# A change to a kernel

A Trainium2 kernel in Tile for eight cores. Each change is traced through the code before it is run; then its result is given, and at the end why.

## The inputs

From the reference program:

~~~python
kernel_name = 'mk_xattn_ffn_d1_seqx_r4_246e97'
~~~

The reference program's inputs, by name, type and shape, before any split over the cores:

~~~text
x: bfloat16 [2, 1024, 256]
ctx_1024: bfloat16 [2, 77, 256]
L0_xattn_Wq: bfloat16 [256, 256]
L0_xattn_bq: bfloat16 [256]
L0_xattn_Wk: bfloat16 [256, 256]
L0_xattn_bk: bfloat16 [256]
L0_ffn_Wr: bfloat16 [256, 8]
L0_ffn_W1: bfloat16 [8, 256, 1024]
L0_ffn_b1: bfloat16 [8, 1024]
L0_ffn_W2: bfloat16 [8, 1024, 256]
L0_ffn_b2: bfloat16 [8, 256]
~~~

## The kernel

This version passes the check below.

~~~python
from concourse import mybir
import concourse.bass as bass
from concourse.libnrt import PhysicalAddress, logical_to_physical_core_id
from concourse.replica_groups import get_dma_mask_from_physical
BF = mybir.dt.bfloat16
F32 = mybir.dt.float32
I16 = mybir.dt.int16
I32 = mybir.dt.int32
U32 = mybir.dt.uint32
PE_, ACT_, DVE_ = mybir.EngineType.PE, mybir.EngineType.Activation, mybir.EngineType.DVE
ALU = mybir.AluOpType
ACTF = mybir.ActivationFunctionType
AX = mybir.AxisListType
NC8 = ("core_a", "core_b", "hbm")
L = 77
C = 96
E = 8
def input_shard_spec():
    return {"x": (None, NC8, None)}
def kernel(tc, ins, outs):
    nc = tc.nc
    x, ctx = ins["x"], ins["ctx_1024"]
    Wq, bq, Wk, bk = (ins["L0_xattn_" + n] for n in ("Wq", "bq", "Wk", "bk"))
    Wr, W1, b1, W2, b2 = (ins["L0_ffn_" + n] for n in ("Wr", "W1", "b1", "W2", "b2"))
    out = outs[0]
    V, S, G, T = nc.vector, nc.scalar, nc.gpsimd, nc.tensor
    groups = [list(range(8))]
    with (
        tc.sbuf_pool(name="sb", bufs=1) as sb,
        tc.psum_pool(name="psy", bufs=1) as psy,
        tc.psum_pool(name="ps", bufs=6) as ps,
    ):
        cnt = [0]
        def sbt(shape, dt, name):
            return sb.tile(shape, dt, name=name)
        def pst(shape, dt=F32):
            cnt[0] += 1
            return ps.tile(shape, dt, tag="ps", name=f"ps{cnt[0]}")
        def scopy(o, i):
            S.activation(o, i, ACTF.Copy)
        ms = tc.manual_schedule()
        ms.__enter__()
        xt = sbt([128, 2, 256], BF, "xt")
        ct = sbt([L, 2, 256], BF, "ct")
        wq = sbt([128, 2, 256], BF, "wq")
        wk = sbt([128, 2, 256], BF, "wk")
        wr = sbt([128, 2, 8], BF, "wr")
        rqk = sbt([4, 128], BF, "rqk")
        rb1 = sbt([64, 128], BF, "rb1")
        b2r = sbt([8, 256], BF, "b2r")
        w1 = sbt([128, E, 2, 1024], BF, "w1")
        w2 = sbt([128, E, 8, 256], BF, "w2")
        S.preload_act_table_set("natural_log_exp_and_others")
        nc.sync.dma_start(out=xt[:], in_=x.rearrange("b t d -> t b d"))
        nc.scalar.dma_start(out=wk[:], in_=Wk.rearrange("(k p) d -> p k d", p=128))
        nc.sync.dma_start(out=wq[:], in_=Wq.rearrange("(k p) d -> p k d", p=128))
        nc.scalar.dma_start(out=ct[:], in_=ctx.rearrange("b t d -> t b d"))
        nc.sync.dma_start(out=rqk[0:2, :], in_=bq.rearrange("(k p) -> k p", p=128))
        nc.scalar.dma_start(out=rqk[2:4, :], in_=bk.rearrange("(k p) -> k p", p=128))
        for e in range(E):
            nc.sync.dma_start(out=w1[:, e], in_=W1[e].rearrange("(k p) f -> p k f", p=128))
            nc.sync.dma_start(out=w2[:, e], in_=W2[e].rearrange("(k p) d -> p k d", p=128))
            if e == 1:
                nc.sync.dma_start(out=b2r[:], in_=b2[:, :])
        pid = nc.sync.partition_id()
        ident = sbt([128, 128], BF, "ident")
        ones = sbt([128, 128], BF, "ones")
        zeros = sbt([128, 128], BF, "zeros")
        pw = sbt([128, 2], F32, "pw")
        mean_w = sbt([128, 128], BF, "mean_w")
        eights = sbt([128, 128], BF, "eights")
        w8f = sbt([128, 8], F32, "w8f")
        w8r = sbt([1, 8], BF, "w8r")
        upper8 = sbt([128, 128], BF, "upper8")
        slot = sbt([128, E, C], I16, "slot")
        slotc = sbt([128, E], F32, "slotc")
        wrc = sbt([128, 2, 8], F32, "wrc")
        wrh = sbt([128, 2, 2, 9], BF, "wrh")
        V.memset(ones[:], 1.0)
        V.memset(zeros[:], 0.0)
        V.memset(pw[:], 1e-5)
        V.memset(mean_w[:], 1.0 / 256)
        V.memset(eights[:], 8.0)
        V.memset(wrh[:, 0, :, 8:9], -1.0 / 256)
        V.memset(wrh[:, 1, :, 8:9], 0.0)
        G.affine_select(out=ident[:], in_=ones[:], compare_op=ALU.is_equal, fill=0.0,
                        base=0, pattern=[[-1, 128]], channel_multiplier=1)
        nc.gpsimd.dma_start(out=wr[:], in_=Wr.rearrange("(k p) e -> p k e", p=128))
        nc.gpsimd.dma_start(out=rb1[:], in_=b1.rearrange("e (k p) -> (e k) p", p=128))
        G.iota(w8f[:], pattern=[[-1, 8]], base=8, channel_multiplier=0,
               allow_small_or_imprecise_dtypes=True)
        G.tensor_copy(w8r[:], w8f[0:1, :])
        G.affine_select(out=upper8[:], in_=eights[:], compare_op=ALU.is_gt, fill=0.0,
                        base=0, pattern=[[1, 128]], channel_multiplier=-1)
        def warm(n):
            pw_ = pst([128, 64])
            for _ in range(n):
                T.matmul(pw_[:], ones[:], ones[:, 0:64], start=True, stop=True)
        fall = [sbt([128, 8, 256], BF, f"fall{b}") for b in range(2)]
        st = sbt([128, 2, 6], F32, "st")
        mv = sbt([128, 2, 2], F32, "mv")
        ve = sbt([128, 2], F32, "ve")
        r1 = sbt([128, 2], F32, "r1")
        xn = sbt([128, 2, 256], BF, "xn")
        xT = sbt([128, 2, 2, 128], BF, "xT")
        A = sbt([128, 2, 256], BF, "A")
        ctxT = sbt([128, 2, 2, L], BF, "ctxT")
        bqk = sbt([128, 4], BF, "bqk")
        b1c = sbt([128, 64], BF, "b1c")
        uv = sbt([128, 4], F32, "uv")
        vb = sbt([128, 2, 128], BF, "vb")
        M = sbt([128, 2, 2, L], BF, "M")
        xnT = sbt([128, 2, 2, 128], BF, "xnT")
        warm(36)
        for b in range(2):
            V.bn_stats(st[:, b], xt[:, b])
        for b in range(2):
            V.bn_aggr(mv[:, b], st[:, b])
        S.activation(ve[:], mv[:, :, 1], ACTF.Ln, bias=pw[:, 0:1])
        S.activation(r1[:], ve[:], ACTF.Exp, scale=-0.5)
        px = pst([128, 2, 2, 128], BF)
        for b in range(2):
            for k in range(2):
                T.transpose(px[:, b, k, :], xt[:, b, k * 128:(k + 1) * 128], ident[:])
        for b in range(2):
            V.tensor_scalar(xn[:, b], xt[:, b], mv[:, b, 0:1], r1[:, b:b + 1], ALU.subtract, ALU.mult)
        scopy(xT[:], px[:])
        warm(10)
        pas = [None, None]
        for m in (1, 0):
            pas[m] = pst([128, 256])
            for k in range(2):
                T.matmul(pas[m][:], wk[:, k, m * 128:(m + 1) * 128], wq[:, k, :], start=(k == 0), stop=(k == 1))
        V.tensor_scalar(A[:, 1, :], pas[1][:], 1.0 / 32, None, ALU.mult)
        S.activation(A[:, 0, :], pas[0][:], ACTF.Copy, scale=1.0 / 32)
        pr = pst([128, 4], BF)
        T.transpose(pr[:], rqk[:], ident[:4, :4])
        pc = pst([128, 2, 2, L + 1], BF)
        for k in range(2):
            for b in range(2):
                T.transpose(pc[:, k, b, 0:L], ct[:, b, k * 128:(k + 1) * 128], ident[:L, :L])
        pwr = pst([128, 8])
        for k in range(2):
            T.matmul(pwr[:], mean_w[:], wr[:, k, :], start=(k == 0), stop=(k == 1))
        V.tensor_copy(bqk[:], pr[:])
        V.tensor_copy(ctxT[:], pc[:, :, :, 0:L])
        pxn = pst([128, 2, 2, 128], BF)
        for b in range(2):
            for k in range(2):
                T.transpose(pxn[:, b, k, :], xn[:, b, k * 128:(k + 1) * 128], ident[:])
        V.tensor_copy(xnT[:], pxn[:])
        puv = pst([128, 4])
        for m in range(2):
            for k in range(2):
                T.matmul(puv[:, m:m + 1], wk[:, k, m * 128:(m + 1) * 128], bqk[:, k:k + 1], start=(k == 0), stop=(k == 1))
        for m in range(2):
            for k in range(2):
                T.matmul(puv[:, 2 + m:3 + m], wq[:, k, m * 128:(m + 1) * 128], bqk[:, 2 + k:3 + k], start=(k == 0), stop=(k == 1))
        V.tensor_scalar(uv[:], puv[:], 1.0 / 32, None, ALU.mult)
        G.tensor_copy(vb[:], uv[:, 0:2].unsqueeze(2).to_broadcast([128, 2, 128]))
        warm(4)
        pms = [pst([128, 2, L]) for _ in range(2)]
        for m in range(2):
            for k in (1, 0):
                T.matmul(pms[m][:], A[:, k, m * 128:(m + 1) * 128], ctxT[:, k, :, :], start=(k == 1), stop=(k == 0))
        S.activation(M[:, 0], pms[0][:], ACTF.Identity, bias=uv[:, 2:3])
        V.tensor_scalar(M[:, 1], pms[1][:], uv[:, 3:4], None, ALU.add)
        V.tensor_tensor(wrc[:], wr[:], pwr[:].unsqueeze(1).to_broadcast([128, 2, 8]), ALU.subtract)
        V.tensor_copy(wrh[:, 0, :, 0:8], wrc[:])
        V.tensor_tensor(wrh[:, 1, :, 0:8], wrc[:], wrh[:, 0, :, 0:8], ALU.subtract)
        G.iota(slot[:], pattern=[[-1, E], [8, C]], base=8, channel_multiplier=0)
        G.iota(slotc[:], pattern=[[-1, E]], base=8, channel_multiplier=8,
               allow_small_or_imprecise_dtypes=True)
        warm(10)
        psc = pst([128, 2, L])
        for b in range(2):
            for k in range(2):
                T.matmul(psc[:, b], xnT[:, b, k, :], M[:, k, b, :], start=(k == 0), stop=False)
            for k in range(2):
                T.matmul(psc[:, b], vb[:, k, :], ctxT[:, k, b, :], start=False, stop=(k == 1))
        g = sbt([L, 2, 2, 9], BF, "g")
        pg = pst([L, 2, 9])
        for b in range(2):
            for i in range(4):
                k, h_ = i // 2, i % 2
                T.matmul(pg[:, b, :], ctxT[:, k, b, :], wrh[:, h_, k, :], start=(i == 0), stop=(i == 3))
        nmx = sbt([128, 2], F32, "nmx")
        Pe = sbt([128, 2, L], F32, "Pe")
        P = sbt([128, 2, L], BF, "P")
        sm = sbt([128, 2], F32, "sm")
        rs = sbt([128, 2], F32, "rs")
        PT = sbt([L, 2, 128], BF, "PT")
        V.tensor_reduce(nmx[:], psc[:], AX.X, ALU.max, negate=True)
        V.tensor_copy(g[:, 0], pg[:])
        V.tensor_tensor(g[:, 1], pg[:], g[:, 0], ALU.subtract)
        for b in range(2):
            S.activation(Pe[:, b], psc[:, b], ACTF.Exp, bias=nmx[:, b:b + 1], accum_out=sm[:, b:b + 1])
        pys = [psy.tile([128, 256], F32, name=f"py{b}") for b in range(2)]
        for b in range(2):
            T.matmul(pys[b][:], ident[:], xt[:, b], start=True, stop=False, skip_group_check=True)
        plg = pst([128, 2, 9])
        T.matmul(plg[:], zeros[:], ones[:, 0:18], start=True, stop=False, skip_group_check=True)
        for b in range(2):
            for i in range(4):
                k, h_ = i // 2, i % 2
                T.matmul(plg[:, b], xT[:, b, k, :], wrh[:, h_, k, :], start=False, stop=False, skip_group_check=True)
        warm(18)
        V.reciprocal(rs[:], sm[:])
        V.tensor_tensor(P[:], Pe[:], rs[:].unsqueeze(2).to_broadcast([128, 2, L]), ALU.mult)
        ppt = pst([L, 2, 128], BF)
        for b in range(2):
            T.transpose(ppt[:, b], P[:, b], ident[:])
        V.tensor_copy(PT[:], ppt[:])
        warm(6)
        for b in range(2):
            for h_ in range(2):
                T.matmul(plg[:, b], PT[:, b], g[:, h_, b, :], start=False, stop=(h_ == 1), skip_group_check=True)
        for b in range(2):
            T.matmul(pys[b][:], PT[:, b], ct[:, b, :], start=False, stop=False, skip_group_check=True)
        warm(20)
        lm = sbt([128, 2], F32, "lm")
        lmn = sbt([128, 2], F32, "lmn")
        ew = sbt([128, 2, 8], F32, "ew")
        code = sbt([128, 2], F32, "code")
        oh = sbt([128, 2, 8], BF, "oh")
        ohr = sbt([128, 2, 8], F32, "ohr")
        pos = sbt([128, 2], F32, "pos")
        nmu = sbt([128, 2], F32, "nmu")
        mu = sbt([128, 2], F32, "mu")
        nmr = sbt([128, 1], F32, "nmr")
        lg = sbt([128, 2, 8], F32, "lg")
        sq = sbt([128, 256], F32, "sq")
        ssq = sbt([128, 2], F32, "ssq")
        ve2 = sbt([128, 2], F32, "ve2")
        r2 = sbt([128, 2], F32, "r2")
        h = sbt([128, 2, 256], BF, "h")
        nb2 = sbt([128, 2], F32, "nb2")
        el = sbt([128, 2, 8], F32, "el")
        pe = sbt([128, 2], F32, "pe")
        pmx = sbt([128, 2], F32, "pmx")
        ohg = sbt([128, 2, 8], BF, "ohg")
        Sm = sbt([128, 2, E, C], BF, "Sm")
        r8 = sbt([128, 2], F32, "r8")
        dg = sbt([128, 3, 2, 128], BF, "dg")
        posr = sbt([C, 2, 128], F32, "posr")
        gater = sbt([C, 2, 128], F32, "gater")
        V.tensor_copy(nmu[:], plg[:, :, 8])
        V.tensor_reduce(lm[:], plg[:, :, 0:8], AX.X, ALU.max)
        for b in range(2):
            S.activation(sq[:], pys[b][:], ACTF.Square, bias=nmu[:, b:b + 1], accum_out=ssq[:, b:b + 1])
        for b in range(2):
            V.scalar_tensor_tensor(ew[:, b], plg[:, b, 0:8], lm[:, b:b + 1], w8f[:], ALU.is_equal, ALU.mult)
        V.tensor_reduce(code[:], ew[:], AX.X, ALU.max)
        V.tensor_tensor(oh[:], w8f[:].unsqueeze(1).to_broadcast([128, 2, 8]),
                        code[:].unsqueeze(2).to_broadcast([128, 2, 8]), ALU.is_equal)
        V.tensor_scalar(mu[:], nmu[:], -1.0, None, ALU.mult)
        V.tensor_scalar(lmn[:], lm[:], -1.0, None, ALU.mult)
        V.tensor_copy(lg[:], plg[:, :, 0:8])
        S.activation(ve2[:], ssq[:], ACTF.Ln, bias=pw[:, 0:1], scale=1.0 / 256)
        S.activation(r2[:], ve2[:], ACTF.Exp, scale=-0.5)
        prk = pst([128, 2, 8])
        T.matmul(prk[:], zeros[:], ones[:, 0:16], start=True, stop=False, skip_group_check=True)
        for b in range(2):
            T.matmul(prk[:, b], ones[0:1, :], w8r[:], start=False, stop=False, skip_group_check=True)
        T.matmul(prk[:, 1], eights[:], oh[:, 0], start=False, stop=False, skip_group_check=True)
        for b in range(2):
            T.matmul(prk[:, b], upper8[:], oh[:, b], start=False, stop=True, skip_group_check=True)
        warm(16)
        prb = pst([128, 64], BF)
        T.transpose(prb[:], rb1[:], ident[:64, :64])
        pcnt = pst([128, 8])
        for b in range(2):
            T.matmul(pcnt[:], ones[:], oh[:, b], start=(b == 0), stop=(b == 1))
        warm(14)
        for b in range(2):
            V.tensor_tensor_reduce(ohr[:, b], oh[:, b], prk[:, b], 1.0, 0.0, ALU.mult, ALU.add, pos[:, b:b + 1])
        G.tensor_tensor(nmr[:], nmu[:, 1:2], r2[:, 1:2], ALU.mult)
        G.tensor_tensor(nb2[:], lmn[:], r2[:], ALU.mult)
        def build_s(hf):
            for b in range(2):
                V.tensor_scalar(Sm[:, b, hf * 4:hf * 4 + 4], slot[:, hf * 4:hf * 4 + 4], pos[:, b:b + 1], None, ALU.is_equal)
        build_s(0)
        G.tensor_tensor(r8[:], pos[:], code[:], ALU.subtract)
        for b in range(2):
            G.tensor_scalar(dg[:, 0, b], ident[:], r8[:, b:b + 1], None, ALU.mult)
            G.tensor_scalar(dg[:, 1, b], ident[:], code[:, b:b + 1], None, ALU.mult)
        S.activation(h[:, 1], pys[1][:], ACTF.Identity, bias=nmr[:], scale=r2[:, 1:2])
        V.tensor_scalar(h[:, 0], pys[0][:], mu[:, 0:1], r2[:, 0:1], ALU.subtract, ALU.mult)
        build_s(1)
        for b in range(2):
            S.activation(el[:, b], lg[:, b], ACTF.Exp, bias=nb2[:, b:b + 1], scale=r2[:, b:b + 1],
                         accum_out=pe[:, b:b + 1])
        V.tensor_copy(b1c[:], prb[:])
        key = sbt([128, 8], F32, "key")
        m8 = sbt([128, 8], F32, "m8")
        i8 = sbt([128, 8], U32, "i8")
        ef = sbt([128, 2], F32, "ef")
        kB = sbt([128, 1], F32, "kB")
        sel = sbt([128, 1], F32, "sel")
        dif = sbt([128, 1], F32, "dif")
        d2 = sbt([128, 1], F32, "d2")
        mB = sbt([128, 1], F32, "mB")
        ovd = sbt([128, 2], F32, "ovd")
        ovi = sbt([128, 2], I32, "ovi")
        ovn = sbt([128, 2], I32, "ovn")
        hs = sbt([128, 2, E, C], BF, "hs")
        pds = {}
        for hf in range(2):
            for k in range(2):
                pd = pst([128, 4, C])
                pds[hf, k] = pd
                for b in range(2):
                    T.matmul(pd[:], h[:, b, k * 128:(k + 1) * 128], Sm[:, b, hf * 4:hf * 4 + 4, :],
                             start=(b == 0), stop=(b == 1))
        V.tensor_copy(hs[:, 0, 0:4, :], pds[0, 0][:])
        scopy(hs[:, 1, 0:4, :], pds[0, 1][:])
        V.scalar_tensor_tensor(key[:], pcnt[:], 8.0, w8f[:], ALU.mult, ALU.add)
        V.max(m8[:], key[:])
        V.max_index(i8[:], m8[:], key[:])
        G.tensor_copy(ef[:], i8[:, 0:2])
        V.tensor_scalar(kB[:], m8[:, 0:1], float(8 * C), None, ALU.subtract)
        V.tensor_tensor(sel[:], kB[:], m8[:, 1:2], ALU.is_gt)
        V.tensor_tensor(mB[:], kB[:], m8[:, 1:2], ALU.max)
        G.tensor_scalar(ovd[:], ef[:], float(8 * C), None, ALU.subtract)
        G.tensor_tensor(dif[:], ef[:, 0:1], ef[:, 1:2], ALU.subtract)
        G.tensor_scalar(d2[:], dif[:], float(8 * C), sel[:, 0:1], ALU.subtract, ALU.mult)
        G.tensor_scalar(dif[:], dif[:], sel[:, 0:1], None, ALU.mult)
        G.tensor_tensor(ovd[:, 1:2], ovd[:, 1:2], d2[:], ALU.add)
        G.tensor_tensor(ef[:, 1:2], ef[:, 1:2], dif[:], ALU.add)
        G.tensor_copy(ovi[:], ef[:])
        G.tensor_copy(ovn[:, 0:1], m8[:, 0:1])
        G.tensor_copy(ovn[:, 1:2], mB[:])
        STs = sbt([C, E, 2, 128], BF, "STs")
        ohT = sbt([8, 2, 128], BF, "ohT")
        def rows_of(i0, i1, dst, copy):
            pb = pst([C, 2, 128])
            for i in range(i0, i1):
                T.matmul(pb[:], ones[:, 0:C], dg[:, i], start=(i == i0), stop=(i == i1 - 1))
            copy(dst[:], pb[:])
        def build_st(e):
            V.scalar_tensor_tensor(STs[:, e], posr[:], slotc[0:C, e:e + 1], gater[:], ALU.is_equal, ALU.mult)
        def b2_prep():
            po_ = pst([8, 2, 128], BF)
            for b in range(2):
                T.transpose(po_[:, b, :], ohg[:, b], ident[:])
            V.tensor_copy(ohT[:], po_[:])
        def b2_term():
            for b in range(2):
                T.matmul(pys[b][:], ohT[:, b, :], b2r[:], start=False, stop=False, skip_group_check=True)
        gls = {}
        osb = {}
        def mm1(e):
            gl = sb.tile([128, 8, C], BF, tag="gl", bufs=4, name=f"gl{e}")
            gls[e] = gl
            for hf in range(2):
                p1 = pst([128, 4, C])
                for j in range(4):
                    ft = hf * 4 + j
                    for k in range(2):
                        T.matmul(p1[:, j], w1[:, e, k, ft * 128:(ft + 1) * 128], hs[:, k, e, :],
                                 start=(k == 0), stop=(k == 1))
                z = sb.tile([128, 4, C], BF, tag="z", bufs=4, name=f"z{e}{hf}")
                V.tensor_tensor(z[:], p1[:], b1c[:, e * 8 + hf * 4:e * 8 + hf * 4 + 4].unsqueeze(2).to_broadcast([128, 4, C]), ALU.add)
                S.activation(gl[:, hf * 4:hf * 4 + 4], z[:], ACTF.Gelu)
        def mm2(e):
            p2 = pst([C, 256])
            for ft in range(8):
                T.matmul(p2[:], gls[e][:, ft], w2[:, e, ft, :], start=(ft == 0), stop=(ft == 7))
            o = sb.tile([C, 256], BF, tag="o", bufs=4, name=f"o{e}")
            osb[e] = o
            scopy(o[:], p2[:])
        def comb(e):
            for b in range(2):
                T.matmul(pys[b][:], STs[:, e, b, :], osb[e][:], start=False, stop=(e == E - 1),
                         skip_group_check=True)
        mm1(0)
        V.reciprocal(pmx[:], pe[:])
        V.tensor_copy(hs[:, 0, 4:8, :], pds[1, 0][:])
        scopy(hs[:, 1, 4:8, :], pds[1, 1][:])
        mm1(1)
        for b in range(2):
            G.tensor_scalar(ohg[:, b], oh[:, b], pmx[:, b:b + 1], None, ALU.mult)
            G.tensor_scalar(dg[:, 2, b], ident[:], pmx[:, b:b + 1], None, ALU.mult)
        mm1(2)
        mm2(0)
        rows_of(0, 2, posr, V.tensor_copy)
        rows_of(2, 3, gater, V.tensor_copy)
        mm2(1)
        build_st(0)
        mm1(3)
        b2_prep()
        mm2(2)
        build_st(1)
        comb(0)
        for e in range(3, E):
            if e + 1 < E:
                mm1(e + 1)
            build_st(e - 1)
            if e == 5:
                b2_term()
            if e + 1 < E:
                mm2(e)
            comb(e - 2)
        build_st(E - 1)
        p2 = pst([C, 256])
        for ft in range(8):
            T.matmul(p2[:], gls[E - 1][:, ft], w2[:, E - 1, ft, :], start=(ft == 0), stop=(ft == 7))
            if ft == 3:
                comb(E - 2)
        ov_ps = [pst([128, 2, C]), pst([C, 2, 128], BF), pst([128, 4, C]), pst([128, 4, C]), pst([C, 256])]
        def overflow(w):
            e = nc.values_load(ovi[0:1, w:w + 1], engines=[PE_, DVE_], min_val=0, max_val=E - 1,
                               skip_runtime_bounds_check_because="an index from max_index over 8 experts")
            pw_ = sb.tile([128, 2], F32, name=f"ov_pos{w}")
            V.tensor_scalar(pw_[:], pos[:], ovd[:, w:w + 1], None, ALU.add)
            s2 = sb.tile([128, 2, C], BF, name=f"ov_s{w}")
            g2 = sb.tile([128, 2, C], BF, name=f"ov_g{w}")
            for b in range(2):
                V.tensor_scalar(s2[:, b], slot[:, 0], pw_[:, b:b + 1], None, ALU.is_equal)
                V.tensor_scalar(g2[:, b], slot[:, 0], pw_[:, b:b + 1], pmx[:, b:b + 1], ALU.is_equal, ALU.mult)
            b1e = sb.tile([128, 8], BF, name=f"ov_b{w}")
            V.tensor_copy(b1e[:], b1c[:].rearrange("p (e f) -> p e f", e=E)[:, bass.ds(e, 1), :].rearrange("p o f -> p (o f)"))
            pd = ov_ps[0]
            for k in range(2):
                for b in range(2):
                    T.matmul(pd[:, k], h[:, b, k * 128:(k + 1) * 128], s2[:, b], start=(b == 0), stop=(b == 1))
            hs2 = sb.tile([128, 2, C], BF, name=f"ov_h{w}")
            V.tensor_copy(hs2[:], pd[:])
            pt_ = ov_ps[1]
            for b in range(2):
                T.transpose(pt_[:, b, :], g2[:, b], ident[:])
            st2 = sb.tile([C, 2, 128], BF, name=f"ov_st{w}")
            V.tensor_copy(st2[:], pt_[:])
            gl2 = sb.tile([128, 8, C], BF, name=f"ov_gl{w}")
            z2 = sb.tile([128, 8, C], BF, name=f"ov_z{w}")
            for hf in range(2):
                p1 = ov_ps[2 + hf]
                for j in range(4):
                    ft = hf * 4 + j
                    for k in range(2):
                        T.matmul(p1[:, j], w1[:, bass.ds(e, 1), k, ft * 128:(ft + 1) * 128].rearrange("p o f -> p (o f)"),
                                 hs2[:, k], start=(k == 0), stop=(k == 1))
                V.tensor_tensor(z2[:, hf * 4:hf * 4 + 4], p1[:],
                                b1e[:, hf * 4:hf * 4 + 4].unsqueeze(2).to_broadcast([128, 4, C]), ALU.add)
                S.activation(gl2[:, hf * 4:hf * 4 + 4], z2[:, hf * 4:hf * 4 + 4], ACTF.Gelu)
            p2 = ov_ps[4]
            for ft in range(8):
                T.matmul(p2[:], gl2[:, ft], w2[:, bass.ds(e, 1), ft, :].rearrange("p o f -> p (o f)"),
                         start=(ft == 0), stop=(ft == 7))
            o2 = sb.tile([C, 256], BF, name=f"ov_o{w}")
            V.tensor_copy(o2[:], p2[:])
            for b in range(2):
                T.matmul(pys[b][:], st2[:, b, :], o2[:], start=False, stop=True, skip_group_check=True)
        why = "a token count"
        n0 = nc.values_load(ovn[0:1, 0:1], engines=[PE_, ACT_, DVE_], min_val=0, max_val=4095,
                            skip_runtime_bounds_check_because=why)
        with tc.If(n0 > 8 * C + 8):
            overflow(0)
            n1 = nc.values_load(ovn[0:1, 1:2], engines=[PE_, ACT_, DVE_], min_val=0, max_val=4095,
                                skip_runtime_bounds_check_because=why)
            with tc.If(n1 > 8 * C + 8):
                overflow(1)
        osb[E - 1] = sbt([C, 256], BF, "o_last")
        scopy(osb[E - 1][:], p2[:])
        comb(E - 1)
        fins = [sbt([128, 256], BF, f"fin{b}") for b in range(2)]
        V.tensor_copy(fins[0][:], pys[0][:])
        scopy(fins[1][:], pys[1][:])
        ms.__exit__(None, None, None)
        pieces = [(b, slice(q * 64, q * 64 + 64)) for b in range(2) for q in range(2)]
        with tc.collective(replica_groups=groups, shared_outs=[f[:] for f in fall], sems=4) as cc:
            for arm in tc.SwitchCoreId([mybir.EngineType.Pool], n=128):
                rank = arm.logical % 8
                phys = [logical_to_physical_core_id(arm.logical - rank + r, arm.node_id_4) for r in range(8)]
                root = PhysicalAddress.from_phys(phys[0], node_id=arm.pa.node_id)
                for i, (b, q) in enumerate(pieces):
                    cc.remote_dma(
                        fall[b][q, rank], fins[b][q, :], remote_sem=cc.sems[i], pid=root.pnc, routing_id=root.rid,
                        dma_engine_mask=get_dma_mask_from_physical(arm.pa.phys, root.phys))
                if rank == 0:
                    total = sum(get_dma_mask_from_physical(p, root.phys).bit_count() for p in phys)
                    for i, (b, q) in enumerate(pieces):
                        cc.wait_inc(cc.sems[i], total, acquire=[fall[b][q]])
        with tc.If(pid == 0):
            for b, q in pieces:
                nc.sync.dma_start(out=out[b].rearrange("(r t) d -> t r d", t=128)[q], in_=fall[b][q])
~~~

## The check

Each version is built for the chip and then run in the instruction-level simulator with its race detector on. The run must end, and the outputs must be finite and agree with the reference within bounds. A version can fail by a data race, a semaphore race, a deadlock, NaN or inf, wrong values, a read of memory that it has not written, or a refusal by the build. The simulator fills memory that was never written with NaN and refuses most reads of bytes that still belong to an earlier tile. Tile gives a tile its slot at its first write; tiles of one tag take their slots in the order in which the code first writes them, while other ready work may be reordered; a deadlock over slots is found when the kernel is built.

## Change 1, to the kernel above

~~~diff
--- before.py
+++ after.py
@@ -57,11 +57,21 @@
         nc.scalar.dma_start(out=ct[:], in_=ctx.rearrange("b t d -> t b d"))
         nc.sync.dma_start(out=rqk[0:2, :], in_=bq.rearrange("(k p) -> k p", p=128))
         nc.scalar.dma_start(out=rqk[2:4, :], in_=bk.rearrange("(k p) -> k p", p=128))
-        for e in range(E):
+        def load_w1(e):
             nc.sync.dma_start(out=w1[:, e], in_=W1[e].rearrange("(k p) f -> p k f", p=128))
-            nc.sync.dma_start(out=w2[:, e], in_=W2[e].rearrange("(k p) d -> p k d", p=128))
+        def load_w2(e, n=1):
+            for i in range(n):
+                f = slice(i * 8 // n, (i + 1) * 8 // n)
+                nc.sync.dma_start(out=w2[:, e, f], in_=W2[e].rearrange("(k p) d -> p k d", p=128)[:, f])
+        for e in range(E - 2):
+            load_w1(e)
+            load_w2(e)
             if e == 1:
                 nc.sync.dma_start(out=b2r[:], in_=b2[:, :])
+        load_w1(E - 2)
+        load_w1(E - 1)
+        load_w2(E - 2)
+        load_w2(E - 1, 2)
         pid = nc.sync.partition_id()
         ident = sbt([128, 128], BF, "ident")
         ones = sbt([128, 128], BF, "ones")
@@ -73,7 +83,9 @@
         w8r = sbt([1, 8], BF, "w8r")
         upper8 = sbt([128, 128], BF, "upper8")
         slot = sbt([128, E, C], I16, "slot")
-        slotc = sbt([128, E], F32, "slotc")
+        NCH = 7
+        chn = [128, 128, 128, C, C, C, C]
+        slotc = sbt([128, NCH], F32, "slotc")
         wrc = sbt([128, 2, 8], F32, "wrc")
         wrh = sbt([128, 2, 2, 9], BF, "wrh")
         V.memset(ones[:], 1.0)
@@ -169,8 +181,11 @@
         V.tensor_copy(wrh[:, 0, :, 0:8], wrc[:])
         V.tensor_tensor(wrh[:, 1, :, 0:8], wrc[:], wrh[:, 0, :, 0:8], ALU.subtract)
         G.iota(slot[:], pattern=[[-1, E], [8, C]], base=8, channel_multiplier=0)
-        G.iota(slotc[:], pattern=[[-1, E]], base=8, channel_multiplier=8,
-               allow_small_or_imprecise_dtypes=True)
+        for j, p0, n, base in ((3, 0, 4, 4), (0, 0, 1, 8), (0, 96, 1, 7), (1, 0, 1, 8 * 32 + 7), (1, 64, 1, 6),
+                               (2, 0, 1, 5 - 8 * 32), (2, 0, -1, 8 * 64 + 6)):
+            p1_ = 128 if n > 0 else 32
+            G.iota(slotc[p0:p1_, j:j + abs(n)], pattern=[[-1, abs(n)]], base=base, channel_multiplier=8,
+                   allow_small_or_imprecise_dtypes=True)
         warm(10)
         psc = pst([128, 2, L])
         for b in range(2):
@@ -242,8 +257,8 @@
         Sm = sbt([128, 2, E, C], BF, "Sm")
         r8 = sbt([128, 2], F32, "r8")
         dg = sbt([128, 3, 2, 128], BF, "dg")
-        posr = sbt([C, 2, 128], F32, "posr")
-        gater = sbt([C, 2, 128], F32, "gater")
+        posr = sbt([128, 2, 128], F32, "posr")
+        gater = sbt([128, 2, 128], F32, "gater")
         V.tensor_copy(nmu[:], plg[:, :, 8])
         V.tensor_reduce(lm[:], plg[:, :, 0:8], AX.X, ALU.max)
         for b in range(2):
@@ -291,6 +306,10 @@
             S.activation(el[:, b], lg[:, b], ACTF.Exp, bias=nb2[:, b:b + 1], scale=r2[:, b:b + 1],
                          accum_out=pe[:, b:b + 1])
         V.tensor_copy(b1c[:], prb[:])
+        V.reciprocal(pmx[:], pe[:])
+        for b in range(2):
+            G.tensor_scalar(dg[:, 2, b], ident[:], pmx[:, b:b + 1], None, ALU.mult)
+            G.tensor_scalar(ohg[:, b], oh[:, b], pmx[:, b:b + 1], None, ALU.mult)
         key = sbt([128, 8], F32, "key")
         m8 = sbt([128, 8], F32, "m8")
         i8 = sbt([128, 8], U32, "i8")
@@ -330,15 +349,16 @@
         G.tensor_copy(ovi[:], ef[:])
         G.tensor_copy(ovn[:, 0:1], m8[:, 0:1])
         G.tensor_copy(ovn[:, 1:2], mB[:])
-        STs = sbt([C, E, 2, 128], BF, "STs")
+        STs = sbt([128, NCH, 2, 128], BF, "STs")
         ohT = sbt([8, 2, 128], BF, "ohT")
         def rows_of(i0, i1, dst, copy):
-            pb = pst([C, 2, 128])
+            pb = pst([128, 2, 128])
             for i in range(i0, i1):
-                T.matmul(pb[:], ones[:, 0:C], dg[:, i], start=(i == i0), stop=(i == i1 - 1))
+                T.matmul(pb[:], ones[:], dg[:, i], start=(i == i0), stop=(i == i1 - 1))
             copy(dst[:], pb[:])
-        def build_st(e):
-            V.scalar_tensor_tensor(STs[:, e], posr[:], slotc[0:C, e:e + 1], gater[:], ALU.is_equal, ALU.mult)
+        def build_st(j):
+            n = chn[j]
+            V.scalar_tensor_tensor(STs[0:n, j], posr[0:n], slotc[0:n, j:j + 1], gater[0:n], ALU.is_equal, ALU.mult)
         def b2_prep():
             po_ = pst([8, 2, 128], BF)
             for b in range(2):
@@ -349,6 +369,7 @@
                 T.matmul(pys[b][:], ohT[:, b, :], b2r[:], start=False, stop=False, skip_group_check=True)
         gls = {}
         osb = {}
+        oT = sbt([128, 2, 7 * C], BF, "oT")
         def mm1(e):
             gl = sb.tile([128, 8, C], BF, tag="gl", bufs=4, name=f"gl{e}")
             gls[e] = gl
@@ -363,50 +384,59 @@
                 V.tensor_tensor(z[:], p1[:], b1c[:, e * 8 + hf * 4:e * 8 + hf * 4 + 4].unsqueeze(2).to_broadcast([128, 4, C]), ALU.add)
                 S.activation(gl[:, hf * 4:hf * 4 + 4], z[:], ACTF.Gelu)
         def mm2(e):
-            p2 = pst([C, 256])
-            for ft in range(8):
-                T.matmul(p2[:], gls[e][:, ft], w2[:, e, ft, :], start=(ft == 0), stop=(ft == 7))
-            o = sb.tile([C, 256], BF, tag="o", bufs=4, name=f"o{e}")
-            osb[e] = o
-            scopy(o[:], p2[:])
-        def comb(e):
-            for b in range(2):
-                T.matmul(pys[b][:], STs[:, e, b, :], osb[e][:], start=False, stop=(e == E - 1),
-                         skip_group_check=True)
+            p2 = pst([128, 2, C])
+            for k in range(2):
+                for ft in range(8):
+                    T.matmul(p2[:, k], w2[:, e, ft, k * 128:(k + 1) * 128], gls[e][:, ft], start=(ft == 0), stop=(ft == 7))
+            scopy(oT[:, :, e * C:(e + 1) * C], p2[:])
+        def turn(j):
+            n = chn[j]
+            s0 = sum(chn[:j])
+            po = pst([n, 2, 128], BF)
+            for k in range(2):
+                T.transpose(po[:, k], oT[:, k, s0:s0 + n], ident[:])
+            o = sb.tile([128, 256], BF, tag="o", bufs=4, name=f"o{j}")
+            osb[j] = o
+            scopy(o[0:n, :], po[:].rearrange("p k d -> p (k d)"))
+        def comb(j):
+            n = chn[j]
+            for b in range(2):
+                T.matmul(pys[b][:], STs[0:n, j, b, :], osb[j][0:n, :], start=False, stop=False, skip_group_check=True)
         mm1(0)
-        V.reciprocal(pmx[:], pe[:])
         V.tensor_copy(hs[:, 0, 4:8, :], pds[1, 0][:])
         scopy(hs[:, 1, 4:8, :], pds[1, 1][:])
         mm1(1)
-        for b in range(2):
-            G.tensor_scalar(ohg[:, b], oh[:, b], pmx[:, b:b + 1], None, ALU.mult)
-            G.tensor_scalar(dg[:, 2, b], ident[:], pmx[:, b:b + 1], None, ALU.mult)
         mm1(2)
         mm2(0)
         rows_of(0, 2, posr, V.tensor_copy)
         rows_of(2, 3, gater, V.tensor_copy)
+        mm1(3)
         mm2(1)
         build_st(0)
-        mm1(3)
         b2_prep()
-        mm2(2)
-        build_st(1)
-        comb(0)
-        for e in range(3, E):
-            if e + 1 < E:
-                mm1(e + 1)
+        for e in range(2, E - 1):
+            if e + 2 < E:
+                mm1(e + 2)
             build_st(e - 1)
+            mm2(e)
+            turn(e - 2)
+            if e >= 3:
+                comb(e - 3)
             if e == 5:
                 b2_term()
-            if e + 1 < E:
-                mm2(e)
-            comb(e - 2)
-        build_st(E - 1)
-        p2 = pst([C, 256])
-        for ft in range(8):
-            T.matmul(p2[:], gls[E - 1][:, ft], w2[:, E - 1, ft, :], start=(ft == 0), stop=(ft == 7))
-            if ft == 3:
-                comb(E - 2)
+        build_st(NCH - 1)
+        comb(NCH - 3)
+        last = [pst([C, 128]) for _ in range(2)]
+        def mm2_last(k, fts):
+            for ft in fts:
+                T.matmul(last[k][:], gls[E - 1][:, ft], w2[:, E - 1, ft, k * 128:(k + 1) * 128],
+                         start=(ft == 0), stop=(ft == 7))
+        mm2_last(0, range(4))
+        turn(NCH - 2)
+        mm2_last(1, range(4))
+        mm2_last(0, range(4, 8))
+        comb(NCH - 2)
+        mm2_last(1, range(4, 8))
         ov_ps = [pst([128, 2, C]), pst([C, 2, 128], BF), pst([128, 4, C]), pst([128, 4, C]), pst([C, 256])]
         def overflow(w):
             e = nc.values_load(ovi[0:1, w:w + 1], engines=[PE_, DVE_], min_val=0, max_val=E - 1,
@@ -460,9 +490,13 @@
                                 skip_runtime_bounds_check_because=why)
             with tc.If(n1 > 8 * C + 8):
                 overflow(1)
-        osb[E - 1] = sbt([C, 256], BF, "o_last")
-        scopy(osb[E - 1][:], p2[:])
-        comb(E - 1)
+        o_last = [sbt([C, 128], BF, f"o_last{k}") for k in range(2)]
+        V.tensor_copy(o_last[0][:], last[0][:])
+        scopy(o_last[1][:], last[1][:])
+        for k in range(2):
+            for b in range(2):
+                T.matmul(pys[b][:, k * 128:(k + 1) * 128], STs[0:C, NCH - 1, b, :], o_last[k][:], start=False,
+                         stop=(k == 1), skip_group_check=True)
         fins = [sbt([128, 256], BF, f"fin{b}") for b in range(2)]
         V.tensor_copy(fins[0][:], pys[0][:])
         scopy(fins[1][:], pys[1][:])
~~~

### Trace

1. Hunks in order.
   - Loads: `load_w1`/`load_w2` reorder the sync queue; w2 for expert 7 comes in two halves.
   - `slotc` becomes [128, 7], with `chn = [128,128,128,96,96,96,96]`, filled by seven iotas.
   - `posr`, `gater`, `STs` go to 128 rows, `STs` with 7 chunks.
   - The `pmx` reciprocal and the `dg[:, 2]`, `ohg` products move earlier.
   - `mm2` writes a transposed product into `oT`; `turn` transposes it back into `o`; `comb` works per chunk.
   - The schedule is rewritten. Two PSUM tiles `last` of tag "ps" replace the single last `p2`.
   - The tail copies `last` into `o_last` and adds it in column halves.

2. Loads. `load_w2(7, 2)` takes f = 0..4, then 4..8, over the `(k p)` view's k dimension. With `load_w2(e)` for 0..5 and 6, and `load_w1` for 0..5, 6 and 7, every byte of w1 and w2 is still written. `b2r` still loads at e == 1, inside `range(6)`. Closed.

3. Does `slotc` carry the right value for each row? Slot (e, c) needs 8 - e + 8c, and the stream position is 96e + c.
   - Chunk 0: rows 0..95 are e0, 8+8p; rows 96..127 are e1, base 7 counted from row 96.
   - Chunk 1: rows 0..63 are e1 with c = 32+p, so 256+7+8p; rows 64.. are e2, base 6.
   - Chunk 2: rows 32.. are e3 with c = p-32, so 5-256+8p; rows 0..31 are e2 with c = 64+p, so 512+6+8p, from the n = -1 entry.
   - Chunks 3..6: 4-i+8p, e4..e7.

   All agree when the channel counts from the operand's first row. No printed line shows that counting for a nonzero start; bases 7 and 6 are consistent with it. Later overlapping iotas are writes to one tile, which Tile orders. The starts 96 (32 rows) and 64 (64 rows) stay within the partitions.

4. Moved `pmx`. `V.reciprocal(pmx[:], pe[:])` waits for the two `el` activations. Those wait for `nb2` on G, `r2`, and `lg` copied earlier on V. G's `dg[:, 2]` and `ohg` then wait for V. No instruction that `el` needs sits behind the reciprocal, so no cycle arises. `rows_of(2, 3, ...)` reads `dg[:, 2]` later. Closed.

5. `mm2`: `p2` is [128, 2, 96] F32, 768 bytes, one bank. The k = 0 group runs all eight ft, then k = 1 starts. The Trainium skill's PSUM page says a starting matmul clears the bank's bits but not the data; group 0 is finished by then, so its sums stay. The operands are [128, 128] by [128, 96], legal.

6. `turn` and `comb`, by trips.
   - e=2: mm1(4), build_st(1), mm2(2), turn(0) on columns 0..128, from experts 0 and 1.
   - e=4: mm1(6), mm2(4), turn(2) on 256..384, from experts 2 and 3, comb(1).
   - e=6: build_st(5), mm2(6), turn(4) on 480..576 (expert 5), comb(3).
   - Afterwards build_st(6), comb(4), turn(5) on 576..672 (expert 6), comb(5).

   `oT` holds 7·96 = 672 columns, all written before they are read. `o` is written and read on rows 0:n only. Chunk 6 is expert 7, added at the end.

7. SBUF slots. `gl` has 4 buffers: mm1(4) follows mm2(0), and mm1(7) at e=5 follows mm2(3) at e=4. `o`: o4 at e=6 follows comb(0) at e=3. `z` passes straight to the Gelu. No wait there looks backwards. SBUF growth is a few KiB at most; no sum is needed.

8. PSUM slots in the stream. `ps` has `bufs=6`, all of tag "ps"; `psy` holds py0 and py1 in the other two of the eight banks. `pds` and the first two p1 tiles need six at most, as before. In the loop each p1, p2 and po is copied out right after its matmuls, so slots rotate.

9. PSUM slots at the tail. The first writes in order are last[0] by `mm2_last(0, range(4))`, po of `turn(5)`, then last[1] by `mm2_last(1, range(4))`. po is freed after its scopy. Both `last` tiles are read only by `V.tensor_copy(o_last[0][:], last[0][:])` and `scopy(o_last[1][:], last[1][:])`, which stand after the whole `with tc.If(n0 > 8 * C + 8)`. So two of the six slots are held through the If.

10. How many slots does the If need? `ov_ps` has five tiles of the same tag. `overflow(0)` writes them in the order pd, pt_, p1 of hf 0, p1 of hf 1, p2. `overflow(1)`, nested in the same If, uses all five again, so none is released at the end of its use in `overflow(0)`; each one's last accessor is in `overflow(1)`. Two held plus pd, pt_, p1, p1 make 6. The fifth, `p2 = ov_ps[4]`, needs a seventh slot.

11. Can anything free one? The passing kernel kept one `p2` across the If, and 1 + 5 = 6 fits exactly; the change makes it 2 + 5 = 7. The ov tiles are released only after `overflow(1)`, which follows the stuck first write of ov_ps[4]. The `last` tiles are released by copies placed behind the If under `manual_schedule`, and Tile schedules an If as one discrete unit, so code after it cannot slip inside. Both ways out lie behind the waiting write. That the branch may not be taken at run time does not matter, since slots are assigned during the build.

12. Tail numerics: k = 0 and 1 write columns 0..127 and 128..255 of each pys with `start=False`, adding on set bits; STs chunk 6 rows 0:96 match `o_last`. Nothing wrong there.

13. Weighing: the loads, chunk values, trips and accumulation hold, with iota's row counting the only lesser doubt. The slot count of seven live tiles for six banks at the overflow branch does not depend on data or on reordering, and it is met while the kernel is built. The forecast is a deadlock over PSUM slots.

Verdict before the run: it deadlocks (chance of passing: 6 in 100).

### Result

The version deadlocked.

~~~text
concourse.bass_interp.DeadlockException: Deadlock detected!
Tile ps65_981 (needed by I-991, BassTileConditionalBlock from kernel.py::487) is waiting for a slot of tag 'ps' of pool 'ps' (bufs=6); only 2 of that tag's slots are held (by ps62_956, ps63_957), but this control-flow block can't start until as many are free as its body uses.
If the tiles on a line above must be live at the same time, raise bufs= for their tag or give some of them another tag.
Core 0, ins I-1116, InstTensorCopy from kernel.py::494 deadlocked waiting for instruction I-991, BassTileConditionalBlock from kernel.py::487 to start in instruction I-1116
Core 0, ins I-1117, InstActivation from kernel.py::40 deadlocked waiting for instruction I-991, BassTileConditionalBlock from kernel.py::487 to start in instruction I-1117
Core 0, ins I-1118, InstMatmult from kernel.py::498 deadlocked waiting for instruction I-1116, InstTensorCopy from kernel.py::494 to complete in instruction I-1118
Core 0, ins I-1118, InstMatmult from kernel.py::498 deadlocked waiting for instruction I-1048, InstMatmult from kernel.py::483 to start in instruction I-1118
Core 0, ins I-1118, InstMatmult from kernel.py::498 deadlocked waiting for instruction I-991, BassTileConditionalBlock from kernel.py::487 to start in instruction I-1118
Core 0, ins I-1118, InstMatmult from kernel.py::498 deadlocked waiting for instruction I-1112, InstMatmult from kernel.py::483 to start in instruction I-1118
Core 0, ins I-1119, InstMatmult from kernel.py::498 deadlocked waiting for instruction I-1116, InstTensorCopy from kernel.py::494 to complete in instruction I-1119
Core 0, ins I-1119, InstMatmult from kernel.py::498 deadlocked waiting for instruction I-1118, InstMatmult from kernel.py::498 to start in instruction I-1119
Core 0, ins I-1119, InstMatmult from kernel.py::498 deadlocked waiting for 
~~~

## Why change 1 failed

Another version passed the same check. Against the failing version:

~~~diff
--- before.py
+++ after.py
@@ -437,7 +437,7 @@
         mm2_last(0, range(4, 8))
         comb(NCH - 2)
         mm2_last(1, range(4, 8))
-        ov_ps = [pst([128, 2, C]), pst([C, 2, 128], BF), pst([128, 4, C]), pst([128, 4, C]), pst([C, 256])]
+        ov_ps = [pst([128, 256]), pst([C, 2, 128], BF), pst([128, 4, C]), pst([128, 4, C])]
         def overflow(w):
             e = nc.values_load(ovi[0:1, w:w + 1], engines=[PE_, DVE_], min_val=0, max_val=E - 1,
                                skip_runtime_bounds_check_because="an index from max_index over 8 experts")
@@ -450,12 +450,12 @@
                 V.tensor_scalar(g2[:, b], slot[:, 0], pw_[:, b:b + 1], pmx[:, b:b + 1], ALU.is_equal, ALU.mult)
             b1e = sb.tile([128, 8], BF, name=f"ov_b{w}")
             V.tensor_copy(b1e[:], b1c[:].rearrange("p (e f) -> p e f", e=E)[:, bass.ds(e, 1), :].rearrange("p o f -> p (o f)"))
-            pd = ov_ps[0]
+            pd = ov_ps[0][:, 0:2 * C].rearrange("p (k c) -> p k c", k=2)
             for k in range(2):
                 for b in range(2):
                     T.matmul(pd[:, k], h[:, b, k * 128:(k + 1) * 128], s2[:, b], start=(b == 0), stop=(b == 1))
             hs2 = sb.tile([128, 2, C], BF, name=f"ov_h{w}")
-            V.tensor_copy(hs2[:], pd[:])
+            V.tensor_copy(hs2[:], pd)
             pt_ = ov_ps[1]
             for b in range(2):
                 T.transpose(pt_[:, b, :], g2[:, b], ident[:])
@@ -473,12 +473,12 @@
                 V.tensor_tensor(z2[:, hf * 4:hf * 4 + 4], p1[:],
                                 b1e[:, hf * 4:hf * 4 + 4].unsqueeze(2).to_broadcast([128, 4, C]), ALU.add)
                 S.activation(gl2[:, hf * 4:hf * 4 + 4], z2[:, hf * 4:hf * 4 + 4], ACTF.Gelu)
-            p2 = ov_ps[4]
+            p2 = ov_ps[0][0:C, :]
             for ft in range(8):
-                T.matmul(p2[:], gl2[:, ft], w2[:, bass.ds(e, 1), ft, :].rearrange("p o f -> p (o f)"),
+                T.matmul(p2, gl2[:, ft], w2[:, bass.ds(e, 1), ft, :].rearrange("p o f -> p (o f)"),
                          start=(ft == 0), stop=(ft == 7))
             o2 = sb.tile([C, 256], BF, name=f"ov_o{w}")
-            V.tensor_copy(o2[:], p2[:])
+            V.tensor_copy(o2[:], p2)
             for b in range(2):
                 T.matmul(pys[b][:], st2[:, b, :], o2[:], start=False, stop=True, skip_group_check=True)
         why = "a token count"
~~~

The tail now keeps two PSUM tiles of tag "ps" live across the overflow branch: `last = [pst([C, 128]) for _ in range(2)]`. Their only readers, `V.tensor_copy(o_last[0][:], last[0][:])` and `scopy(o_last[1][:], last[1][:])`, stand after `with tc.If(n0 > 8 * C + 8)`. The body of that If uses five further tiles of the tag, `ov_ps`. The pool has `bufs=6`.

The rule comes from the message: a control-flow block "can't start until as many are free as its body uses". Two slots are held, by ps62_956 and ps63_957, so four are free and five are needed. The block I-991 cannot start. The copies I-1116 and I-1117, which would free the two slots, wait for I-991 to start, which closes the cycle. In the passing kernel one `p2` was held there, and 1 + 5 = 6 fitted.

The repair cuts `ov_ps` to four tiles: `pd` becomes a view of `ov_ps[0]`, and `p2 = ov_ps[0][0:C, :]` reuses that tile after `V.tensor_copy(hs2[:], pd)` has read it. Then 2 + 4 = 6. This cures the cycle, since one tile fewer is really needed.

On a chip. The build stops while the instructions are being ordered, so no program exists and nothing reaches a chip.

The trace in hindsight. Steps 9 to 11 decided it: two held tiles plus five against six slots.

Step 11 is false in "the stuck first write of ov_ps[4]" and "the waiting write", which place the wait at one write inside the branch. The message says the whole block cannot start until as many slots are free as its body uses, here five, so nothing in it is written; it waits with 2 held and 4 free. Step 10's total of seven against six stands.

Step 7 is false in "mm2(3) at e=4": the loop runs `mm2(e)`, so mm2(3) comes at e=3. It still precedes mm1(7), so the slot conclusion there holds.

Step 3 left open how iota counts channels from a nonzero start row. The repaired version leaves those iotas unchanged and passes, which settles the values in the simulator.

To carry over. When a change adds a PSUM tile that is written before a Tile If and read only after it, add the tiles of that tag held across the If to all those its body uses, nested If included, and compare the sum with `bufs`.
